# A change to a kernel

A Trainium2 kernel in raw Bass. Each change is traced through the code before it is run; then its result is given, and at the end why.

## The inputs

The reference program's inputs, by name, type and shape:

~~~text
x: float32 [64, 32, 128]
ctx_2048: float32 [64, 257, 256]
L0_xattn_w_qkv: float32 [384, 128]
L0_xattn_w_proj: float32 [128, 128]
L0_xattn_b_proj: float32 [128]
L0_attn_time_maa_x: float32 [1, 1, 128]
L0_attn_time_maa_w: float32 [1, 1, 128]
L0_attn_time_maa_k: float32 [1, 1, 128]
L0_attn_time_maa_v: float32 [1, 1, 128]
L0_attn_time_maa_r: float32 [1, 1, 128]
L0_attn_time_maa_g: float32 [1, 1, 128]
L0_attn_time_maa_w1: float32 [128, 160]
L0_attn_time_maa_w2: float32 [5, 32, 128]
L0_attn_time_decay: float32 [1, 1, 128]
L0_attn_time_decay_w1: float32 [128, 64]
L0_attn_time_decay_w2: float32 [64, 128]
L0_attn_time_faaaa: float32 [16, 8]
L0_attn_W_r: float32 [128, 128]
L0_attn_W_k: float32 [128, 128]
L0_attn_W_v: float32 [128, 128]
L0_attn_W_g: float32 [128, 128]
L0_attn_W_o: float32 [128, 128]
L0_attn_ln_w: float32 [128]
L0_attn_ln_b: float32 [128]
L0_ffn_gate_w: float32 [128, 8]
L0_ffn_Wg: float32 [8, 128, 352]
L0_ffn_Wu: float32 [8, 128, 352]
L0_ffn_Wd: float32 [8, 352, 128]
L0_ffn_Sg: float32 [128, 176]
L0_ffn_Su: float32 [128, 176]
L0_ffn_Sd: float32 [176, 128]
~~~

## The kernel

This version passes the check below. Parts that the changes do not touch are left out, as marked.

~~~python
from contextlib import ExitStack
import concourse.bass as bass
from concourse import mybir
F32 = mybir.dt.float32
F32R = mybir.dt.float32r
ALU = mybir.AluOpType
ACT = mybir.ActivationFunctionType
AX = mybir.AxisListType
P = 128
C = 128
B = 64
N = 32
NT = B * N // P
BLK = 512
NB = B * N // BLK
TPB = BLK // P
SPB = BLK // N
H = 16
D = C // H
G = 4
HG = H // G
NCTX = 257
KC = 2
KEYS = NCTX + N
LN_EPS = 1e-5
GN_EPS = 1e-5 * 64
TM = 32
TD = 64
# ... lines 29 to 34 stand in the diff
TIME_W_DMAS = 20
FFN_W_DMAS = 10
def expert_chunks(width):
    n = -(-width // P)
    size = -(-width // (16 * n)) * 16
    return [(s, min(size, width - s)) for s in range(0, width, size)]
def perceiver_layer(nc, t, out):
# ... lines 42 to 44 left out
    with ExitStack() as whole:
        def sem(name):
            return whole.enter_context(nc.semaphore(name))
        def sb(name, shape, scope=whole):
            return scope.enter_context(nc.sbuf_tensor(name, shape, F32))
        psum = whole.enter_context(nc.psum_tensor("psum", [P, 8, BLK], F32))
        bank = [psum[:, i, :] for i in range(8)]
        x_res = sb("x_res", [P, NT, C])
        x_cen = sb("x_cen", [P, NT, C])
        x_sq = sb("x_sq", [P, NT, C])
        ln_T = sb("ln_T", [P, B * N])
        ln_sum = sb("ln_sum", [P, NT])
        ln_negmean = sb("ln_negmean", [P, NT])
        ln_sqsum = sb("ln_sqsum", [P, NT])
        ln_var = sb("ln_var", [P, NT])
        ln_rstd = sb("ln_rstd", [P, NT])
        minus_half = sb("minus_half", [P, NT])
        ones = sb("ones", [P, G])
        ident = sb("ident", [P, P])
# ... lines 64 to 70 left out
        decay_w1 = sb("decay_w1", [P, TD])
        decay_w2 = sb("decay_w2", [TD, C])
        w_time = sb("w_time", [P, 5, C])
        param_rows = sb("param_rows", [NPAR, C])
# ... lines 75 to 81 stand in the diff
        s_time_w_in = sem("s_time_w_in")
        s_ffn_w_in = sem("s_ffn_w_in")
        s_x_in = [sem(f"s_x_in{i}") for i in range(NB)]
# ... lines 85 to 89 left out
        s_ln_var = sem("s_ln_var")
        s_ln_rstd = sem("s_ln_rstd")
        s_ln_norm = sem("s_ln_norm")
        s_ln_turned = sem("s_ln_turned")
        s_ln_T = sem("s_ln_T")
        s_const = sem("s_const")
        def ln_vector(v, which, x_ready=None):
            at = NB * which
            def centre(n):
                tiles = slice(TPB * n, TPB * n + TPB)
# ... lines 100 to 108 left out
            def variance(n):
                tiles = slice(TPB * n, TPB * n + TPB)
# ... lines 111 to 129 left out
        def ln_scalar_square(act, which, blocks):
            for n in blocks:
                tiles = slice(TPB * n, TPB * n + TPB)
                act.wait_ge(s_ln_cen, NB * which + n + 1)
                nc.scalar.activation(x_sq[:, tiles, :], x_cen[:, tiles, :], ACT.Square).then_inc(s_ln_sq, 1)
# ... lines 135 to 138 left out
        def ln_gpsimd(pool, which):
            for n in range(NB):
                tiles = slice(TPB * n, TPB * n + TPB)
                pool.wait_ge(s_ln_var, NB * which + n + 1)
                nc.gpsimd.tensor_tensor(ln_rstd[:, tiles], ln_var[:, tiles], minus_half[:, tiles],
                                        ALU.pow).then_inc(s_ln_rstd, 1)
        def ln_tensor(pe, which, banks):
            for n in range(NB):
                pe.wait_ge(s_ln_norm, NB * which + n + 1)
                if n >= 2:
                    pe.wait_ge(s_ln_T, NB * which + n - 1)
                for k in range(TPB):
                    last = pe.transpose(bank[banks[n % 2]][:, P * k:P * k + P], x_cen[:, TPB * n + k, :], ident[:])
                last.then_inc(s_ln_turned, 1)
        with ExitStack() as scope:
# ... lines 154 to 213 left out
            S_BANK = [(0, 1), (2, 3)]
            PT_BANK = [4, 5]
            KEY_BANK = bank[6]
# ... lines 217 to 234 left out
            def _(sp):
# ... lines 236 to 253 left out
                sp.dma_start(mix_w2[:], mix_w2_rows[0:4 * TM, :]).then_inc(s_time_w_in, 16)
                sp.dma_start(mix_w2_last[:], mix_w2_rows[4 * TM:5 * TM, :]).then_inc(s_time_w_in, 16)
                sp.dma_start(decay_w1[:], t["L0_attn_time_decay_w1"]).then_inc(s_time_w_in, 16)
                sp.dma_start(decay_w2[:], t["L0_attn_time_decay_w2"]).then_inc(s_time_w_in, 16)
                for k, name in enumerate(["W_r", "W_k", "W_v", "W_g", "W_o"]):
                    sp.dma_start(w_time[:, k, :], t["L0_attn_" + name]).then_inc(s_time_w_in, 16)
                for k, name in enumerate(["time_maa_x", "time_maa_w", "time_maa_k", "time_maa_v", "time_maa_r",
                                          "time_maa_g", "time_decay"]):
                    sp.dma_start(param_rows[k:k + 1, :], t["L0_attn_" + name].rearrange("a b c -> (a b) c")).then_inc(s_time_w_in, 16)
                sp.dma_start(param_rows[PAR_BONUS:PAR_BONUS + 1, :],
                             t["L0_attn_time_faaaa"].rearrange("(a h) d -> a (h d)", a=1)).then_inc(s_time_w_in, 16)
                for k, name in ((PAR_LN_W, "ln_w"), (PAR_LN_B, "ln_b")):
                    sp.dma_start(param_rows[k:k + 1, :], t["L0_attn_" + name].rearrange("(a c) -> a c", a=1)).then_inc(s_time_w_in, 16)
                def expert_weights(turn):
                    if turn == 1:
                        sp.dma_start(w_gate[:], t["L0_ffn_Wg"].rearrange("e h i -> h e i")).then_inc(s_ffn_w_in, 16)
                    elif turn == 2:
# ... lines 271 to 277 stand in the diff
                        sp.dma_start(ws_gate[:], t["L0_ffn_Sg"]).then_inc(s_ffn_w_in, 16)
                        sp.dma_start(ws_up[:], t["L0_ffn_Su"]).then_inc(s_ffn_w_in, 16)
                        for k, (start, size) in enumerate(expert_chunks(IS)):
                            sp.dma_start(ws_down[0:size, k, :], t["L0_ffn_Sd"][start:start + size, :]).then_inc(s_ffn_w_in, 16)
# ... lines 282 to 286 left out
                with sp.Fori(TURNS_WITH_WEIGHTS + 1, B // NSLOT) as turn:
# ... lines 288 to 290 left out
            def _(pool):
# ... lines 292 to 302 left out
                g.affine_select(out=ident[:], in_=ident[:], compare_op=ALU.not_equal, fill=1.0, base=0,
                                pattern=[[-1, P]], channel_multiplier=1)
                g.affine_select(out=head_of[:], in_=head_of[:], compare_op=ALU.is_ge, fill=0.0, base=0,
                                pattern=[[-D, H]], channel_multiplier=1)
                link(g.affine_select(out=quad_of[:], in_=quad_of[:], compare_op=ALU.is_ge, fill=0.0, base=0,
                                     pattern=[[-N, G]], channel_multiplier=1))
                g.affine_select(out=head_of[:], in_=head_of[:], compare_op=ALU.is_ge, fill=0.0, base=D - 1,
                                pattern=[[D, H]], channel_multiplier=-1)
# ... lines 311 to 355 left out
                def step(b, u):
                    if not first(b, 1):
                        pack_own(b - 1, (u + 1) % 2)
                    if not (isinstance(b, int) and b == B - 1):
                        ready_q(b + 1, (u + 1) % 2)
                    ready_v(b, u, u % 2)
                    if not first(b, 1):
                        spread(b - 1, (u + 1) % 2)
# ... lines 364 to 403 left out
                def step(b, u):
                    par = u % 2
                    keys_out(b, (u + 1) % 2, (u + 1) % 2, not first(b, 1),
                             not (isinstance(b, int) and b == B - 1))
                    for h in range(2):
                        act.wait_ge(s_max, 2 * b + (h + 1))
                        if h == 0 and not first(b, 2):
                            act.wait_ge(s_pT, 2 * b - 2)
                            act.wait_ge(s_probs_own, b - 1)
                            act.wait_ge(s_inv, b - 1)
                        for k in range(2):
                            gr = 2 * h + k
                            last = nc.scalar.activation(probs[:, par, gr, :], bank[S_BANK[h][k]][:, 0:KEYS], ACT.Exp,
                                                        bias=neg_max[:, par, gr:gr + 1],
                                                        accum_out=row_sum[:, par, gr:gr + 1])
                        last.then_inc(s_exp, 1)
# ... lines 420 to 585 left out
        w_split = {(name, part): whole.enter_context(nc.sbuf_tensor(f"{name}_{part}", shape, F32R))
                   for name, shape in (("gate", [P, E, I]), ("up", [P, E, I]), ("shared_gate", [P, IS]), ("shared_up", [P, IS]))
                   for part in ("high", "low")}
        s_w_high = sem("s_w_high")
        s_w_low = sem("s_w_low")
        def weight_parts(name, e):
            routed, shared = {"gate": (w_gate, ws_gate), "up": (w_up, ws_up)}[name]
            if e < E:
                return routed[:, e, :], w_split[name, "high"][:, e, :], w_split[name, "low"][:, e, :]
            return shared[:], w_split["shared_" + name, "high"][:], w_split["shared_" + name, "low"][:]
        splits = [(name, e) for e in range(E + 1) for name in ("gate", "up")]
        with ExitStack() as scope:
            def tile(name, shape):
                return sb(name, shape, scope)
# ... lines 600 to 613 left out
            key = tile("key", [P, 2, BLK])
            value = tile("value", [P, BLK])
            gate = tile("gate", [P, 2, BLK])
# ... lines 617 to 620 left out
            read = tile("read", [P, LAG + 1, BLK])
# ... lines 622 to 638 left out
            PROD, Y, POST = (4, 5), bank[6], bank[7]
# ... lines 640 to 871 left out
            def _(v):
                ln_vector(v, 1)
                v.wait_ge(s_params, 1)
                for s in order:
# ... lines 876 to 933 left out
                    elif s[0] == "mean":
# ... lines 935 to 939 left out
                        nc.vector.tensor_tensor(y_cen[:], y_sum[:], POST, ALU.subtract).then_inc(s_y_cen, 1)
                    elif s[0] in ("inverse0", "inverse1"):
                        half = int(s[0][-1])
                        part = slice(BLK // 2 * half, BLK // 2 * (half + 1))
# ... lines 944 to 946 left out
                        nc.vector.reciprocal(y_rstd[:, part], y_std[:, part]).then_inc(s_y_rstd, 1)
                    elif s[0] == "norm":
# ... lines 949 to 951 left out
                        nc.vector.tensor_tensor(y_norm[:], y_cen[:], y_rstd[:], ALU.mult).then_inc(s_y_norm, 1)
                    elif s[0] == "output":
                        v.wait_ge(s_out, n + 1)
# ... lines 955 to 1096 stand in the diff
                done = [0]
                def step(ins):
                    done[0] += 1
                    ins.then_inc(s_top, 1)
                    v.wait_ge(s_top, done[0])
# ... lines 1102 to 1156 stand in the diff
        'L0_attn_time_decay', 'L0_attn_time_decay_w1', 'L0_attn_time_decay_w2', 'L0_attn_time_faaaa',
        'L0_attn_W_r', 'L0_attn_W_k', 'L0_attn_W_v', 'L0_attn_W_g', 'L0_attn_W_o',
        'L0_attn_ln_w', 'L0_attn_ln_b', 'L0_ffn_gate_w', 'L0_ffn_Wg', 'L0_ffn_Wu', 'L0_ffn_Wd',
        'L0_ffn_Sg', 'L0_ffn_Su', 'L0_ffn_Sd']
def kernel(**inputs):
# ... lines 1162 to 1167 left out
    for name in _INS:
        a = _np.ascontiguousarray(inputs[name])
        arrays[f"in_{name}"] = a
        handles[name] = nc.dram_tensor(f"in_{name}", a.shape, _mybir.dt.from_np(a.dtype), kind="ExternalInput").ap()
    out = nc.dram_tensor("out_0", (B, N, C), F32, kind="ExternalOutput").ap()
# ... lines 1173 to 1175 left out
~~~

## The check

Each version is built for the chip and then run in the instruction-level simulator with its race detector on. The run must end, and the outputs must be finite and agree with the reference within bounds. A version can fail by a data race, a semaphore race, a deadlock, NaN or inf, wrong values, a read of memory that it has not written, or a refusal by the build. The simulator fills memory that was never written with NaN and refuses most reads of bytes that still belong to an earlier tile.

## Change 1, to the kernel above

~~~diff
--- before.py
+++ after.py
@@ -29,6 +29,11 @@
 E = 8
 I = 352
 IS = 176
+TOP = 2
+TOKENS = B * N
+SLOTS = P
+NTILE = (TOP * TOKENS + E * (SLOTS - 1)) // SLOTS
+DROW = 384
 PAR_X, PAR_W, PAR_K, PAR_V, PAR_R, PAR_G, PAR_DECAY, PAR_BONUS, PAR_LN_W, PAR_LN_B = range(10)
 NPAR = 10
 W_R, W_K, W_V, W_G, W_O = range(5)
@@ -75,7 +80,7 @@
         gate_w = sb("gate_w", [P, E])
         w_gate = sb("w_gate", [P, E, I])
         w_up = sb("w_up", [P, E, I])
-        w_down = sb("w_down", [P, E, len(expert_chunks(I)), C])
+        w_down = sb("w_down", [P, E * DROW])
         ws_gate = sb("ws_gate", [P, IS])
         ws_up = sb("ws_up", [P, IS])
         ws_down = sb("ws_down", [P, len(expert_chunks(IS)), C])
@@ -271,7 +276,7 @@
                         sp.dma_start(w_up[:], t["L0_ffn_Wu"].rearrange("e h i -> h e i")).then_inc(s_ffn_w_in, 16)
                     elif turn == 3:
                         for k, (start, size) in enumerate(expert_chunks(I)):
-                            sp.dma_start(w_down[0:size, :, k, :],
+                            sp.dma_start(w_down[:].rearrange("p (e k c) -> p e k c", e=E, c=C)[0:size, :, k, :],
                                          t["L0_ffn_Wd"][:, start:start + size, :].rearrange("e i c -> i e c")).then_inc(s_ffn_w_in, 16)
                     else:
                         sp.dma_start(gate_w[:], t["L0_ffn_gate_w"]).then_inc(s_ffn_w_in, 16)
@@ -955,142 +960,398 @@
                         tiles = slice(TPB * n, TPB * n + TPB)
                         nc.vector.tensor_tensor(x_res[:, tiles, :], x_res[:, tiles, :],
                                                 POST.rearrange("p (t c) -> p t c", c=C), ALU.add).then_inc(s_x2, 1)
+        w_flat = {key: w[:].rearrange("p e i -> p (e i)") for key, w in w_split.items() if key[0] in ("gate", "up")}
+        x_rows = nc.dram_tensor("x_rows", (TOKENS, C), F32, kind="Internal").ap()
+        y_rows = nc.dram_tensor("y_rows", (1 + TOP * TOKENS + NTILE * SLOTS, C), F32, kind="Internal").ap()
+        x_rows_tiles = x_rows.rearrange("(t p) c -> p t c", p=P)
+        y_rows_tiles = y_rows[1:1 + TOP * TOKENS, :].rearrange("(m t p) c -> p m t c", p=P, m=TOP)
         with ExitStack() as scope:
-            def tile(name, shape):
-                return sb(name, shape, scope)
-            logits = tile("logits", [P, NT, E])
+            def tile(name, shape, dtype=F32):
+                return scope.enter_context(nc.sbuf_tensor(name, shape, dtype))
+            NTK = TOP * NT
+            CHUNK = 8
+            NCHUNK = NTK // CHUNK
+            NXS = 8
+            NYS = 4
+            LEAD = 7
+            GROUP = 8
+            PIECES = expert_chunks(IS)
+            NPIECE = len(PIECES) * NB
+            DOWN = expert_chunks(I)
             rank = tile("rank", [P, E])
+            segment = tile("segment", [P, E, NT])
+            ahead = tile("ahead", [P, P])
+            all_ones = tile("all_ones", [P, P])
+            row_no = tile("row_no", [P, P])
+            tile_no = tile("tile_no", [P, NTILE])
+            tile_no_e = tile("tile_no_e", [1, NTILE, E])
+            token_no = tile("token_no", [P, NTK])
+            spare_row = tile("spare_row", [P, NTILE])
             best = tile("best", [P, NT])
             is_best = tile("is_best", [P, NT, E])
             best_rank = tile("best_rank", [P, NT])
-            first_hot = tile("first_hot", [P, NT, E])
+            hot = tile("hot", [P, TOP, NT, E])
             others = tile("others", [P, NT, E])
             second = tile("second", [P, NT])
             is_second = tile("is_second", [P, NT, E])
             second_rank = tile("second_rank", [P, NT])
-            second_hot = tile("second_hot", [P, NT, E])
             gap = tile("gap", [P, NT])
             gap_exp = tile("gap_exp", [P, NT])
             gap_den = tile("gap_den", [P, NT])
-            prob_first = tile("prob_first", [P, NT])
-            prob_second = tile("prob_second", [P, NT])
-            share_first = tile("share_first", [P, NT, E])
-            share_second = tile("share_second", [P, NT, E])
-            combine = tile("combine", [P, NT, E])
-            silu = tile("silu", [P, 2, BLK])
-            hidden = tile("hidden", [P, 2, len(expert_chunks(I)), BLK])
-            x_high = scope.enter_context(nc.sbuf_tensor("x_high", [P, B * N], F32R))
-            x_low = scope.enter_context(nc.sbuf_tensor("x_low", [P, B * N], F32R))
+            prob = tile("prob", [P, TOP, NT])
+            reach = tile("reach", [P, E, NT])
+            padded = tile("padded", [P, E], mybir.dt.int32)
+            tiles_of = tile("tiles_of", [P, E], mybir.dt.int32)
+            tiles_end = tile("tiles_end", [P, E])
+            base = tile("base", [P, E])
+            place = tile("place", [P, NT, E])
+            chosen = tile("chosen", [P, TOP, NT, E])
+            slot_no = tile("slot_no", [P, NTK], mybir.dt.int32)
+            slot_tile = tile("slot_tile", [P, NTK], mybir.dt.int32)
+            slot_row = tile("slot_row", [P, NTK], mybir.dt.int32)
+            tile_past = tile("tile_past", [1, NTILE, E])
+            tile_expert = tile("tile_expert", [1, NTILE])
+            tile_owner = tile("tile_owner", [1, 40], mybir.dt.int32)
+            row_hot = tile("row_hot", [P, NTK, P])
+            tile_hot, tile_token = [w_gate[:].rearrange("p e i -> p (e i)")[:, NTK * NTILE * k:NTK * NTILE * (k + 1)]
+                                    .rearrange("p (k t) -> p k t", t=NTILE) for k in range(2)]
+            is_spare = tile("is_spare", [P, NTILE])
+            spare_dest = tile("spare_dest", [P, NTILE])
+            token_int = tile("token_int", [P, NTILE], mybir.dt.int32)
+            source_row = tile("source_row", [P, NTILE], mybir.dt.int32)
+            dest_row = tile("dest_row", [P, NTILE], mybir.dt.uint32)
+            x_high = tile("x_high", [P, TOKENS], F32R)
+            x_low = tile("x_low", [P, TOKENS], F32R)
+            sh_silu = tile("sh_silu", [P, 2, BLK])
+            sh_up = tile("sh_up", [P, 2, BLK])
+            sh_hidden = tile("sh_hidden", [P, 2, len(PIECES), BLK])
+            sh_out = tile("sh_out", [P, 2, BLK])
+            xs = tile("xs", [P, NXS, C])
+            xs_high = tile("xs_high", [P, 2, P], F32R)
+            xs_low = tile("xs_low", [P, 2, P], F32R)
+            ex_silu = tile("ex_silu", [P, 2, I])
+            ex_hidden = tile("ex_hidden", [P, 2, I])
+            ex_hidden_T = tile("ex_hidden_T", [P, 2, len(DOWN) * P])
+            ys = tile("ys", [P, NYS, C])
+            y_in = row_hot[:].rearrange("p (n m t) c -> p n m t c", n=NB, m=TOP)
+            s_consts = sem("s_consts")
+            s_rows_out = sem("s_rows_out")
             s_x_high = sem("s_x_high")
             s_x_low = sem("s_x_low")
             s_logits = sem("s_logits")
-            s_logits_out = sem("s_logits_out")
-            s_rank = sem("s_rank")
             s_top = sem("s_top")
             s_gap_exp = sem("s_gap_exp")
-            s_up = sem("s_up")
-            s_silu = sem("s_silu")
-            s_hidden_done = sem("s_hidden_done")
-            s_down = sem("s_down")
-            s_acc = sem("s_acc")
+            s_counts = sem("s_counts")
+            s_one_hot = sem("s_one_hot")
+            s_tile_token = sem("s_tile_token")
+            s_inverse = sem("s_inverse")
+            s_sh_gate = sem("s_sh_gate")
+            s_sh_up = sem("s_sh_up")
+            s_sh_silu = sem("s_sh_silu")
+            s_sh_up_out = sem("s_sh_up_out")
+            s_sh_hidden = sem("s_sh_hidden")
+            s_sh_down = sem("s_sh_down")
+            s_sh_out = sem("s_sh_out")
+            s_sh_added = sem("s_sh_added")
+            s_xs = [sem(f"s_xs{i}") for i in range(NXS)]
+            s_ys = [sem(f"s_ys{i}") for i in range(NYS)]
+            s_xs_turned = sem("s_xs_turned")
+            s_xs_high = sem("s_xs_high")
+            s_xs_low = sem("s_xs_low")
+            s_ex_gate = sem("s_ex_gate")
+            s_ex_up = sem("s_ex_up")
+            s_ex_silu = sem("s_ex_silu")
+            s_ex_hidden = sem("s_ex_hidden")
+            s_ex_turned = sem("s_ex_turned")
+            s_ex_hidden_T = sem("s_ex_hidden_T")
+            s_ex_down = sem("s_ex_down")
+            s_ex_out = sem("s_ex_out")
+            s_y_in = [sem(f"s_y_in{n}") for n in range(NB)]
+            s_y_first = sem("s_y_first")
+            s_final = sem("s_final")
             s_stored = sem("s_stored")
-            GATE_BANK, UP_BANK, DOWN_BANK = (0, 1), (2, 3), (4, 5)
-            experts = [(e, expert_chunks(I)) for e in range(E)] + [(E, expert_chunks(IS))]
-            NEX = len(experts)
-            pieces = [(e, k, start, size) for e, chunks in experts for k, (start, size) in enumerate(chunks)]
-            NPIECE = len(pieces)
-            assert NPIECE % 2 == 0
-            last_piece = {e: q for q, (e, _, _, _) in enumerate(pieces)}
-            TOP_GAP = 9
-            def over_blocks(eng, body):
-                body(0)
-                with eng.Fori(1, NB) as n:
-                    body(n)
-            def later(n, q):
-                return q >= 2 or not isinstance(n, int)
+            LN_BANK = (6, 7)
+            SH_GATE, SH_UP, SH_DOWN = (0, 1), (2, 3), (4, 5)
+            LOGITS = bank[6][:, 0:NT * E].rearrange("p (t e) -> p t e", e=E)
+            BEFORE = bank[7][:, 0:NT * E].rearrange("p (t e) -> p t e", e=E)
+            TOTAL = bank[7][:, NT * E:2 * NT * E]
+            INVERSE = bank[6][:, 0:NTILE]
+            XT_BANK, G_BANK, U_BANK, HT_BANK, Y_BANK = (0, 1), (2, 3), (4, 5), bank[6], bank[7]
+            TOP_SECOND_HOT, TOP_GAP, TOP_PLACED, TOP_COLS, TOP_ROWS, TOP_PROB = 11, 12, 22, 25, 30, 33
             block = scope.enter_context(nc.Block())
             @block.sync
             def _(sp):
                 for n in range(NB):
-                    sp.wait_ge(s_acc, NEX * (n + 1))
                     tiles = slice(TPB * n, TPB * n + TPB)
+                    sp.wait_ge(s_ln_norm, NB * 2 + n + 1)
+                    sp.dma_start(x_rows_tiles[:, tiles, :], x_cen[:, tiles, :]).then_inc(s_rows_out, 16)
+                for i in range(NYS):
+                    sp.wait_ge(s_ys[i], 16 * len(range(i, NTILE, NYS)))
+                for n in range(NB):
+                    tiles = slice(TPB * n, TPB * n + TPB)
+                    sp.dma_start(y_in[:, n, 0], y_rows_tiles[:, 0, tiles, :]).then_inc(s_y_in[n], 16)
+                    sp.dma_start(y_in[:, n, 1], y_rows_tiles[:, 1, tiles, :]).then_inc(s_y_in[n], 16)
+                for n in range(NB):
+                    tiles = slice(TPB * n, TPB * n + TPB)
+                    sp.wait_ge(s_final, n + 1)
                     sp.dma_start(out_tiles[:, tiles, :], x_res[:, tiles, :]).then_inc(s_stored, 16)
                 sp.wait_ge(s_stored, 16 * NB)
             @block.gpsimd
             def _(pool):
-                for e in range(E):
-                    last = nc.gpsimd.memset(rank[:, e:e + 1], float(E - e))
-                last.then_inc(s_rank, 1)
-                ln_gpsimd(pool, 2)
-                for n in range(NB):
+                g = nc.gpsimd
+                def rstd(n):
+                    tiles = slice(TPB * n, TPB * n + TPB)
+                    pool.wait_ge(s_ln_var, NB * 2 + n + 1)
+                    g.tensor_tensor(ln_rstd[:, tiles], ln_var[:, tiles], minus_half[:, tiles], ALU.pow).then_inc(s_ln_rstd, 1)
+                def low_part(n):
                     cols = slice(BLK * n, BLK * n + BLK)
                     pool.wait_ge(s_ln_T, 2 * NB + n + 1)
                     pool.wait_ge(s_x_high, n + 1)
-                    nc.gpsimd.tensor_tensor(x_low[:, cols], ln_T[:, cols], x_high[:, cols].bitcast(F32),
-                                            ALU.subtract).then_inc(s_x_low, 1)
+                    g.tensor_tensor(x_low[:, cols], ln_T[:, cols], x_high[:, cols].bitcast(F32), ALU.subtract).then_inc(s_x_low, 1)
+                def shared_hidden(n):
+                    if n >= 2:
+                        pool.wait_ge(s_sh_down, n - 1)
+                    for k, (start, size) in enumerate(PIECES):
+                        q = len(PIECES) * n + k
+                        pool.wait_ge(s_sh_silu, q + 1)
+                        pool.wait_ge(s_sh_up_out, q + 1)
+                        g.tensor_tensor(sh_hidden[0:size, n % 2, k, :], sh_silu[0:size, q % 2, :], sh_up[0:size, q % 2, :],
+                                        ALU.mult).then_inc(s_sh_hidden, 1)
+                def shared_add(n):
+                    tiles = slice(TPB * n, TPB * n + TPB)
+                    pool.wait_ge(s_sh_out, n + 1)
+                    g.tensor_tensor(x_res[:, tiles, :], x_res[:, tiles, :],
+                                    sh_out[:, n % 2, :].rearrange("p (t c) -> p t c", c=C), ALU.add).then_inc(s_sh_added, 1)
+                for e in range(E):
+                    g.memset(rank[:, e:e + 1], float(E - e))
+                g.memset(segment[:], 1.0)
+                g.memset(all_ones[:], 1.0)
+                g.memset(ahead[:], -1.0)
+                g.iota(row_no[:], [[1, P]], 0, 0, allow_small_or_imprecise_dtypes=True)
+                g.iota(tile_no[:], [[1, NTILE]], 0, 0, allow_small_or_imprecise_dtypes=True)
+                g.iota(tile_no_e[:], [[1, NTILE], [0, E]], 0, 0, allow_small_or_imprecise_dtypes=True)
+                g.iota(token_no[:], [[P, NTK]], 1, 1, allow_small_or_imprecise_dtypes=True)
+                g.iota(spare_row[:], [[SLOTS, NTILE]], 1 + TOP * TOKENS, 1, allow_small_or_imprecise_dtypes=True).then_inc(s_consts, 1)
+                pool.wait_ge(s_consts, 1)
+                g.memset(segment[:, :, 0:1], 0.0)
+                g.affine_select(out=ahead[:], in_=ahead[:], compare_op=ALU.is_ge, fill=0.0, base=0,
+                                pattern=[[-1, P]], channel_multiplier=1).then_inc(s_consts, 1)
+                rstd(0)
+                rstd(1)
+                low_part(0)
+                rstd(2)
+                low_part(1)
+                rstd(3)
+                low_part(2)
+                shared_hidden(0)
+                low_part(3)
+                for n in range(1, NB):
+                    shared_hidden(n)
+                def gather(i):
+                    slot = i % NXS
+                    if i >= NXS:
+                        pool.wait_ge(s_xs_turned, i - NXS + 1)
+                    g.indirect_dma_start(xs[:, slot, :], None, x_rows,
+                                         bass.IndirectOffsetOnAxis(ap=source_row[:, i:i + 1].bitcast(mybir.dt.uint32), axis=0)).then_inc(s_xs[slot], 16)
+                def scatter(i):
+                    slot = i % NYS
+                    pool.wait_ge(s_ex_out, i + 1)
+                    g.indirect_dma_start(y_rows, bass.IndirectOffsetOnAxis(ap=dest_row[:, i:i + 1], axis=0),
+                                         ys[:, slot, :], None).then_inc(s_ys[slot], 16)
+                pool.wait_ge(s_rows_out, 16 * NB)
+                pool.wait_ge(s_top, TOP_ROWS)
+                for i in range(NTILE + LEAD):
+                    if i < NTILE:
+                        gather(i)
+                    if 0 < i <= NB:
+                        shared_add(i - 1)
+                    if i >= LEAD:
+                        scatter(i - LEAD)
             @block.scalar
             def _(act):
-                ln_scalar_square(act, 2, range(NB - 1))
-                for n in range(NB):
-                    if n == 1:
-                        ln_scalar_square(act, 2, [NB - 1])
+                def evacuate(n):
                     cols = slice(BLK * n, BLK * n + BLK)
                     act.wait_ge(s_ln_turned, NB * 2 + n + 1)
-                    nc.scalar.copy(x_high[:, cols], bank[(6, 7)[n % 2]][:]).then_inc(s_x_high, 1)
-                    nc.scalar.copy(ln_T[:, cols], bank[(6, 7)[n % 2]][:]).then_inc(s_ln_T, 1)
-                act.wait_ge(s_logits, 1)
-                nc.scalar.copy(logits[:].rearrange("p t e -> p (t e)"), bank[6][:, 0:NT * E]).then_inc(s_logits_out, 1)
-                act.wait_ge(s_top, TOP_GAP)
-                nc.scalar.activation(gap_exp[:], gap[:], ACT.Exp).then_inc(s_gap_exp, 1)
-                def body(n):
-                    for q, (e, k, start, size) in enumerate(pieces):
-                        act.wait_ge(s_up, NPIECE * n + (q + 1))
-                        if later(n, q):
-                            act.wait_ge(s_hidden_done, NPIECE * n + (q - 1))
-                        nc.scalar.activation(silu[0:size, q % 2, :], bank[GATE_BANK[q % 2]][0:size], ACT.Silu).then_inc(s_silu, 1)
-                over_blocks(act, body)
+                    nc.scalar.copy(x_high[:, cols], bank[LN_BANK[n % 2]][:]).then_inc(s_x_high, 1)
+                    nc.scalar.copy(ln_T[:, cols], bank[LN_BANK[n % 2]][:]).then_inc(s_ln_T, 1)
+                def shared_parts(n):
+                    for k, (start, size) in enumerate(PIECES):
+                        q = len(PIECES) * n + k
+                        if q >= 2:
+                            act.wait_ge(s_sh_hidden, q - 1)
+                        act.wait_ge(s_sh_gate, q + 1)
+                        nc.scalar.activation(sh_silu[0:size, q % 2, :], bank[SH_GATE[q % 2]][0:size], ACT.Silu).then_inc(s_sh_silu, 1)
+                        act.wait_ge(s_sh_up, q + 1)
+                        nc.scalar.copy(sh_up[0:size, q % 2, :], bank[SH_UP[q % 2]][0:size]).then_inc(s_sh_up_out, 1)
+                def shared_out(n):
+                    act.wait_ge(s_sh_down, n + 1)
+                    if n >= 2:
+                        act.wait_ge(s_sh_added, n - 1)
+                    nc.scalar.copy(sh_out[:, n % 2, :], bank[SH_DOWN[n % 2]][:]).then_inc(s_sh_out, 1)
+                ln_scalar_square(act, 2, range(NB - 1))
+                evacuate(0)
+                ln_scalar_square(act, 2, [NB - 1])
+                evacuate(1)
+                shared_parts(0)
+                evacuate(2)
+                evacuate(3)
+                shared_parts(1)
+                shared_parts(2)
+                shared_out(0)
+                shared_out(1)
+                shared_parts(3)
+                def high_part(i):
+                    act.wait_ge(s_xs_turned, i + 1)
+                    if i >= 2:
+                        act.wait_ge(s_ex_up, i - 1)
+                    nc.scalar.copy(xs_high[:, i % 2, :], bank[XT_BANK[i % 2]][:, 0:P]).then_inc(s_xs_high, 1)
+                def silu(i):
+                    act.wait_ge(s_ex_gate, i + 1)
+                    if i >= 2:
+                        act.wait_ge(s_ex_hidden, i - 1)
+                    nc.scalar.activation(ex_silu[:, i % 2, :], bank[G_BANK[i % 2]][:, 0:I], ACT.Silu).then_inc(s_ex_silu, 1)
+                def hidden_T(i):
+                    act.wait_ge(s_ex_turned, i + 1)
+                    if i >= 2:
+                        act.wait_ge(s_ex_down, i - 1)
+                    nc.scalar.copy(ex_hidden_T[:, i % 2, 0:2 * P], HT_BANK[:, 0:2 * P])
+                    nc.scalar.copy(ex_hidden_T[0:DOWN[2][1], i % 2, 2 * P:3 * P],
+                                   HT_BANK[0:DOWN[2][1], 2 * P:3 * P]).then_inc(s_ex_hidden_T, 1)
+                high_part(0)
+                shared_out(2)
+                shared_out(3)
+                for i in range(NTILE + 1):
+                    if i + 1 < NTILE:
+                        high_part(i + 1)
+                    if i < NTILE:
+                        silu(i)
+                    if i:
+                        hidden_T(i - 1)
+                    if i == 1:
+                        act.wait_ge(s_top, TOP_GAP)
+                        nc.scalar.activation(gap_exp[:], gap[:], ACT.Exp).then_inc(s_gap_exp, 1)
             @block.tensor
             def _(pe):
-                ln_tensor(pe, 2, (6, 7))
-                pe.wait_ge(s_ln_T, 3 * NB)
-                for k in range(NT):
-                    last = pe.matmul(bank[6][:, E * k:E * k + E], ln_T[:, P * k:P * k + P], gate_w[:], start=True, stop=True)
-                last.then_inc(s_logits, 1)
                 pe.wait_ge(s_ffn_w_in, 16 * FFN_W_DMAS)
-                pe.wait_ge(s_x_high, NB)
-                pe.wait_ge(s_x_low, NB)
                 pe.wait_ge(s_w_high, len(splits))
                 pe.wait_ge(s_w_low, len(splits))
-                def split_product(out, name, e, start, size, n):
-                    exact, high, low = weight_parts(name, e)
-                    cols = bass.ds(n * BLK, BLK)
+                def turn_rows(n):
+                    pe.wait_ge(s_ln_norm, NB * 2 + n + 1)
+                    if n >= 2:
+                        pe.wait_ge(s_ln_T, NB * 2 + n - 1)
+                    for k in range(TPB):
+                        last = pe.transpose(bank[LN_BANK[n % 2]][:, P * k:P * k + P], x_cen[:, TPB * n + k, :], ident[:])
+                    last.then_inc(s_ln_turned, 1)
+                def shared_product(out, name, start, size, n):
+                    _, high, low = weight_parts(name, E)
+                    cols = slice(BLK * n, BLK * n + BLK)
                     pe.matmul(out, high[:, start:start + size], x_high[:, cols], start=True, stop=False)
                     pe.matmul(out, high[:, start:start + size], x_low[:, cols], start=False, stop=False)
                     return pe.matmul(out, low[:, start:start + size], x_high[:, cols], start=False, stop=True)
-                def down(n, e, chunks):
-                    pe.wait_ge(s_hidden_done, NPIECE * n + (last_piece[e] + 1))
-                    if later(n, e):
-                        pe.wait_ge(s_acc, NEX * n + (e - 1))
+                def shared_up(n):
+                    pe.wait_ge(s_x_low, n + 1)
+                    for k, (start, size) in enumerate(PIECES):
+                        q = len(PIECES) * n + k
+                        if q >= 2:
+                            pe.wait_ge(s_sh_silu, q - 1)
+                        shared_product(bank[SH_GATE[q % 2]][0:size], "gate", start, size, n).then_inc(s_sh_gate, 1)
+                        if q >= 2:
+                            pe.wait_ge(s_sh_up_out, q - 1)
+                        shared_product(bank[SH_UP[q % 2]][0:size], "up", start, size, n).then_inc(s_sh_up, 1)
+                def shared_down(n):
+                    pe.wait_ge(s_sh_hidden, len(PIECES) * (n + 1))
+                    if n >= 2:
+                        pe.wait_ge(s_sh_out, n - 1)
                     for k in range(TPB):
-                        for c, (start, size) in enumerate(chunks):
-                            w = w_down[0:size, e, c, :] if e < E else ws_down[0:size, c, :]
-                            last = pe.matmul(bank[DOWN_BANK[e % 2]][:, C * k:C * k + C],
-                                             hidden[0:size, e % 2, c, P * k:P * k + P], w,
-                                             start=(c == 0), stop=(c == len(chunks) - 1))
-                    last.then_inc(s_down, 1)
-                def body(n):
-                    for e, chunks in experts:
-                        for q, (e_, k, start, size) in enumerate(pieces):
-                            if e_ != e:
-                                continue
-                            if later(n, q):
-                                pe.wait_ge(s_hidden_done, NPIECE * n + (q - 1))
-                            split_product(bank[GATE_BANK[q % 2]][0:size], "gate", e, start, size, n)
-                            split_product(bank[UP_BANK[q % 2]][0:size], "up", e, start, size, n).then_inc(s_up, 1)
-                        if e:
-                            down(n, *experts[e - 1])
-                    down(n, *experts[-1])
-                over_blocks(pe, body)
+                        for c, (start, size) in enumerate(PIECES):
+                            last = pe.matmul(bank[SH_DOWN[n % 2]][:, C * k:C * k + C], sh_hidden[0:size, n % 2, c, P * k:P * k + P],
+                                             ws_down[0:size, c, :], start=(c == 0), stop=(c == len(PIECES) - 1))
+                    last.then_inc(s_sh_down, 1)
+                turn_rows(0)
+                turn_rows(1)
+                shared_up(0)
+                turn_rows(2)
+                turn_rows(3)
+                pe.wait_ge(s_ln_T, 3 * NB)
+                for k in range(NT):
+                    last = pe.matmul(LOGITS[:, k, :], ln_T[:, P * k:P * k + P], gate_w[:], start=True, stop=True)
+                last.then_inc(s_logits, 1)
+                shared_up(1)
+                shared_up(2)
+                shared_down(0)
+                shared_down(1)
+                pe.wait_ge(s_consts, 2)
+                pe.wait_ge(s_top, TOP_SECOND_HOT)
+                for m in range(TOP):
+                    pe.matmul(BEFORE.rearrange("p t e -> p (t e)"), ahead[:], hot[:, m].rearrange("p t e -> p (t e)"),
+                              start=(m == 0), stop=(m == TOP - 1))
+                for m in range(TOP):
+                    last = pe.matmul(TOTAL, all_ones[:], hot[:, m].rearrange("p t e -> p e t"),
+                                     start=(m == 0), stop=(m == TOP - 1))
+                last.then_inc(s_counts, 1)
+                shared_up(3)
+                shared_down(2)
+                for c in range(NCHUNK):
+                    pe.wait_ge(s_one_hot, 2 * c + 2)
+                    pe.wait_ge(s_tile_token, c + 1)
+                    for k in range(CHUNK * c, CHUNK * c + CHUNK):
+                        last = pe.matmul(INVERSE, row_hot[:, k, :], tile_token[:, k, :], start=(k == 0), stop=(k == NTK - 1))
+                last.then_inc(s_inverse, 1)
+                shared_down(3)
+                def owners(first):
+                    return nc.values_load_multi_w_load_instructions(
+                        tile_owner[0:1, first:min(first + GROUP, NTILE)], engines=(mybir.EngineType.PE,), min_val=0, max_val=E - 1,
+                        skip_runtime_bounds_check_because="a sum of at most E - 1 ones, clamped")[1]
+                def turn_slots(i):
+                    pe.wait_ge(s_xs[i % NXS], 16 * (i // NXS + 1))
+                    if i >= 2:
+                        pe.wait_ge(s_xs_low, i - 1)
+                    pe.transpose(bank[XT_BANK[i % 2]][:, 0:P], xs[:, i % NXS, :], ident[:]).then_inc(s_xs_turned, 1)
+                def expert_product(out, name, i, col):
+                    cols = bass.ds(col, I)
+                    pe.matmul(out, xs_high[:, i % 2, :], w_flat[name, "high"][:, cols], start=True, stop=False)
+                    pe.matmul(out, xs_high[:, i % 2, :], w_flat[name, "low"][:, cols], start=False, stop=False)
+                    return pe.matmul(out, xs_low[:, i % 2, :], w_flat[name, "high"][:, cols], start=False, stop=True)
+                def expert_up(i, col):
+                    pe.wait_ge(s_xs_low, i + 1)
+                    if i >= 2:
+                        pe.wait_ge(s_ex_silu, i - 1)
+                    expert_product(bank[G_BANK[i % 2]][:, 0:I], "gate", i, col).then_inc(s_ex_gate, 1)
+                    if i >= 2:
+                        pe.wait_ge(s_ex_hidden, i - 1)
+                    expert_product(bank[U_BANK[i % 2]][:, 0:I], "up", i, col).then_inc(s_ex_up, 1)
+                def turn_hidden(i):
+                    pe.wait_ge(s_ex_hidden, i + 1)
+                    if i:
+                        pe.wait_ge(s_ex_hidden_T, i)
+                    for c, (start, size) in enumerate(DOWN):
+                        last = pe.transpose(HT_BANK[0:size, P * c:P * c + P], ex_hidden[:, i % 2, start:start + size], ident[:])
+                    last.then_inc(s_ex_turned, 1)
+                def expert_down(i, col):
+                    pe.wait_ge(s_ex_hidden_T, i + 1)
+                    if i:
+                        pe.wait_ge(s_ex_out, i)
+                    for c, (start, size) in enumerate(DOWN):
+                        last = pe.matmul(Y_BANK[:, 0:C], ex_hidden_T[0:size, i % 2, P * c:P * c + P],
+                                         w_down[0:size, bass.ds(col + C * c, C)], start=(c == 0), stop=(c == len(DOWN) - 1))
+                    last.then_inc(s_ex_down, 1)
+                pe.wait_ge(s_top, TOP_COLS)
+                pe.wait_ge(s_sh_added, NB - 2)
+                turn_slots(0)
+                owner = []
+                for i in range(NTILE + 2):
+                    if i % GROUP == 0 and i < NTILE:
+                        owner += owners(i)
+                    if i + 1 < NTILE:
+                        turn_slots(i + 1)
+                    if i < NTILE:
+                        if i == 0:
+                            pe.wait_ge(s_sh_out, NB)
+                        expert_up(i, owner[i] * I)
+                    if 0 < i <= NTILE:
+                        turn_hidden(i - 1)
+                    if i >= 2:
+                        expert_down(i - 2, owner[i - 2] * DROW)
             @block.vector
             def _(v):
                 ln_vector(v, 2)
@@ -1102,55 +1363,107 @@
                 def over_experts(a):
                     return a[:].unsqueeze(2).broadcast_to([P, NT, E])
                 ranks = rank[:].unsqueeze(1).broadcast_to([P, NT, E])
-                v.wait_ge(s_logits_out, 1)
-                v.wait_ge(s_rank, 1)
-                step(nc.vector.tensor_reduce(best[:], logits[:], AX.X, ALU.max))
-                step(nc.vector.tensor_tensor(is_best[:], logits[:], over_experts(best), ALU.is_equal))
+                v.wait_ge(s_consts, 2)
+                v.wait_ge(s_logits, 1)
+                step(nc.vector.tensor_reduce(best[:], LOGITS, AX.X, ALU.max))
+                step(nc.vector.tensor_tensor(is_best[:], LOGITS, over_experts(best), ALU.is_equal))
                 step(nc.vector.tensor_tensor(is_best[:], is_best[:], ranks, ALU.mult))
                 step(nc.vector.tensor_reduce(best_rank[:], is_best[:], AX.X, ALU.max))
-                step(nc.vector.tensor_tensor(first_hot[:], is_best[:], over_experts(best_rank), ALU.is_equal))
-                step(nc.vector.scalar_tensor_tensor(others[:], first_hot[:], -3e38, logits[:], ALU.mult, ALU.add))
+                step(nc.vector.tensor_tensor(hot[:, 0], is_best[:], over_experts(best_rank), ALU.is_equal))
+                step(nc.vector.scalar_tensor_tensor(others[:], hot[:, 0], -3e38, LOGITS, ALU.mult, ALU.add))
                 step(nc.vector.tensor_reduce(second[:], others[:], AX.X, ALU.max))
                 step(nc.vector.tensor_tensor(is_second[:], others[:], over_experts(second), ALU.is_equal))
-                step(nc.vector.tensor_tensor(gap[:], second[:], best[:], ALU.subtract))
                 step(nc.vector.tensor_tensor(is_second[:], is_second[:], ranks, ALU.mult))
                 step(nc.vector.tensor_reduce(second_rank[:], is_second[:], AX.X, ALU.max))
-                step(nc.vector.tensor_tensor(second_hot[:], is_second[:], over_experts(second_rank), ALU.is_equal))
-                v.wait_ge(s_gap_exp, 1)
-                step(nc.vector.tensor_scalar(gap_den[:], gap_exp[:], 1.0, None, ALU.add))
-                step(nc.vector.reciprocal(prob_first[:], gap_den[:]))
-                step(nc.vector.tensor_tensor(prob_second[:], gap_exp[:], prob_first[:], ALU.mult))
-                step(nc.vector.tensor_tensor(share_first[:], first_hot[:], over_experts(prob_first), ALU.mult))
-                step(nc.vector.tensor_tensor(share_second[:], second_hot[:], over_experts(prob_second), ALU.mult))
-                step(nc.vector.tensor_tensor(combine[:], share_first[:], share_second[:], ALU.add))
-                def accumulate(n, e):
-                    v.wait_ge(s_down, NEX * n + (e + 1))
-                    if not (isinstance(n, int) and e == 0):
-                        v.wait_ge(s_acc, NEX * n + e)
-                    out_bank = bank[DOWN_BANK[e % 2]]
-                    if e < E:
-                        for k in range(TPB):
-                            row = x_res[:, bass.ds(n * TPB + k, 1), :].rearrange("p a c -> p (a c)")
-                            share = combine[:, bass.ds(n * TPB + k, 1), e:e + 1].rearrange("p a e -> p (a e)")
-                            last = nc.vector.scalar_tensor_tensor(row, out_bank[:, C * k:C * k + C], share, row, ALU.mult, ALU.add)
-                    else:
-                        rows = x_res[:, bass.ds(n * TPB, TPB), :]
-                        last = nc.vector.tensor_tensor(rows, out_bank.rearrange("p (t c) -> p t c", c=C), rows, ALU.add)
-                    last.then_inc(s_acc, 1)
-                def body(n):
-                    for e, chunks in experts:
-                        for q, (e_, k, start, size) in enumerate(pieces):
-                            if e_ != e:
-                                continue
-                            v.wait_ge(s_silu, NPIECE * n + (q + 1))
-                            if k == 0 and later(n, e):
-                                v.wait_ge(s_down, NEX * n + (e - 1))
-                            nc.vector.tensor_tensor(hidden[0:size, e % 2, k, :], silu[0:size, q % 2, :],
-                                                    bank[UP_BANK[q % 2]][0:size], ALU.mult).then_inc(s_hidden_done, 1)
-                        if e:
-                            accumulate(n, e - 1)
-                    accumulate(n, E)
-                over_blocks(v, body)
+                step(nc.vector.tensor_tensor(hot[:, 1], is_second[:], over_experts(second_rank), ALU.is_equal))
+                assert done[0] == TOP_SECOND_HOT
+                step(nc.vector.tensor_tensor(gap[:], second[:], best[:], ALU.subtract))
+                assert done[0] == TOP_GAP
+                v.wait_ge(s_counts, 1)
+                step(nc.vector.tensor_tensor_scan(reach[:].rearrange("p e t -> p (e t)"), segment[:].rearrange("p e t -> p (e t)"),
+                                                  TOTAL, 0.0, ALU.mult, ALU.add))
+                step(nc.vector.tensor_scalar(padded[:], reach[:, :, NT - 1], float(SLOTS - 1), None, ALU.add))
+                step(nc.vector.tensor_scalar(tiles_of[:], padded[:], 7, None, ALU.arith_shift_right))
+                step(nc.vector.tensor_tensor_scan(tiles_end[:], all_ones[:, 0:E], tiles_of[:], 0.0, ALU.mult, ALU.add))
+                step(nc.vector.tensor_tensor(base[:], tiles_end[:], tiles_of[:], ALU.subtract))
+                step(nc.vector.scalar_tensor_tensor(place[:], base[:].unsqueeze(1).broadcast_to([P, NT, E]), float(SLOTS),
+                                                    reach[:].rearrange("p e t -> p t e"), ALU.mult, ALU.add))
+                step(nc.vector.tensor_tensor(place[:], place[:], BEFORE, ALU.add))
+                step(nc.vector.tensor_tensor(chosen[:], hot[:], place[:].unsqueeze(1).broadcast_to([P, TOP, NT, E]), ALU.mult))
+                step(nc.vector.tensor_reduce(slot_no[:], chosen[:].rearrange("p m t e -> p (m t) e"), AX.X, ALU.max))
+                nc.vector.tensor_scalar(slot_row[:], slot_no[:], SLOTS - 1, None, ALU.bitwise_and)
+                step(nc.vector.tensor_scalar(slot_tile[:], slot_no[:], 7, None, ALU.arith_shift_right))
+                assert done[0] == TOP_PLACED
+                for c in range(NCHUNK):
+                    k = slice(CHUNK * c, CHUNK * c + CHUNK)
+                    nc.vector.tensor_tensor(tile_hot[:, k, :], tile_no[:].unsqueeze(1).broadcast_to([P, CHUNK, NTILE]),
+                                            slot_tile[:, k].unsqueeze(2).broadcast_to([P, CHUNK, NTILE]),
+                                            ALU.is_equal).then_inc(s_one_hot, 1)
+                    nc.vector.tensor_tensor(row_hot[:, k, :], row_no[:].unsqueeze(1).broadcast_to([P, CHUNK, P]),
+                                            slot_row[:, k].unsqueeze(2).broadcast_to([P, CHUNK, P]),
+                                            ALU.is_equal).then_inc(s_one_hot, 1)
+                    v.wait_ge(s_one_hot, 2 * c + 1)
+                    nc.vector.tensor_tensor(tile_token[:, k, :], tile_hot[:, k, :],
+                                            token_no[:, k].unsqueeze(2).broadcast_to([P, CHUNK, NTILE]),
+                                            ALU.mult).then_inc(s_tile_token, 1)
+                step(nc.vector.tensor_tensor(tile_past[:], tiles_end[0:1, :].unsqueeze(1).broadcast_to([1, NTILE, E]),
+                                             tile_no_e[:], ALU.is_le))
+                step(nc.vector.tensor_reduce(tile_expert[:], tile_past[:], AX.X, ALU.add))
+                step(nc.vector.tensor_scalar(tile_owner[:, 0:NTILE], tile_expert[:], float(E - 1), None, ALU.min))
+                assert done[0] == TOP_COLS
+                v.wait_ge(s_inverse, 1)
+                step(nc.vector.tensor_scalar(token_int[:], INVERSE, -1.0, None, ALU.add))
+                step(nc.vector.tensor_scalar(source_row[:], token_int[:], TOKENS - 1, None, ALU.bitwise_and))
+                step(nc.vector.tensor_scalar(is_spare[:], INVERSE, 0.0, None, ALU.is_equal))
+                step(nc.vector.tensor_tensor(spare_dest[:], is_spare[:], spare_row[:], ALU.mult))
+                step(nc.vector.tensor_tensor(dest_row[:], spare_dest[:], INVERSE, ALU.add))
+                assert done[0] == TOP_ROWS
+                def low_part(i):
+                    v.wait_ge(s_xs_high, i + 1)
+                    if i >= 2:
+                        v.wait_ge(s_ex_up, i - 1)
+                    nc.vector.tensor_tensor(xs_low[:, i % 2, :], bank[XT_BANK[i % 2]][:, 0:P], xs_high[:, i % 2, :].bitcast(F32),
+                                            ALU.subtract).then_inc(s_xs_low, 1)
+                def hidden(i):
+                    v.wait_ge(s_ex_silu, i + 1)
+                    v.wait_ge(s_ex_up, i + 1)
+                    if i >= 2:
+                        v.wait_ge(s_ex_turned, i - 1)
+                    nc.vector.tensor_tensor(ex_hidden[:, i % 2, :], ex_silu[:, i % 2, :], bank[U_BANK[i % 2]][:, 0:I],
+                                            ALU.mult).then_inc(s_ex_hidden, 1)
+                def down_out(i):
+                    v.wait_ge(s_ex_down, i + 1)
+                    if i >= NYS:
+                        v.wait_ge(s_ys[i % NYS], 16 * (i // NYS))
+                    nc.vector.tensor_copy(ys[:, i % NYS, :], Y_BANK[:, 0:C]).then_inc(s_ex_out, 1)
+                low_part(0)
+                for i in range(NTILE + 2):
+                    if i + 1 < NTILE:
+                        low_part(i + 1)
+                    if i < NTILE:
+                        hidden(i)
+                    if i >= 2:
+                        down_out(i - 2)
+                    if i == 3:
+                        v.wait_ge(s_gap_exp, 1)
+                        step(nc.vector.tensor_scalar(gap_den[:], gap_exp[:], 1.0, None, ALU.add))
+                        step(nc.vector.reciprocal(prob[:, 0], gap_den[:]))
+                        step(nc.vector.tensor_tensor(prob[:, 1], gap_exp[:], prob[:, 0], ALU.mult))
+                        assert done[0] == TOP_PROB
+                v.wait_ge(s_sh_added, NB)
+                for n in range(NB):
+                    v.wait_ge(s_y_in[n], 32)
+                    for k in range(TPB):
+                        row = x_res[:, TPB * n + k, :]
+                        last = nc.vector.scalar_tensor_tensor(row, y_in[:, n, 0, k, :], prob[:, 0, TPB * n + k:TPB * n + k + 1],
+                                                              row, ALU.mult, ALU.add)
+                    last.then_inc(s_y_first, 1)
+                    v.wait_ge(s_y_first, n + 1)
+                    for k in range(TPB):
+                        row = x_res[:, TPB * n + k, :]
+                        last = nc.vector.scalar_tensor_tensor(row, y_in[:, n, 1, k, :], prob[:, 1, TPB * n + k:TPB * n + k + 1],
+                                                              row, ALU.mult, ALU.add)
+                    last.then_inc(s_final, 1)
 _INS = ['x', 'ctx_2048', 'L0_xattn_w_qkv', 'L0_xattn_w_proj', 'L0_xattn_b_proj',
         'L0_attn_time_maa_x', 'L0_attn_time_maa_w', 'L0_attn_time_maa_k', 'L0_attn_time_maa_v',
         'L0_attn_time_maa_r', 'L0_attn_time_maa_g', 'L0_attn_time_maa_w1', 'L0_attn_time_maa_w2',
~~~

### Trace

1. Hunks. (a) New constants: `TOP`=2, `TOKENS`=2048, `SLOTS`=128, `NTILE`=(4096+1016)//128=39, `DROW`=384. (b) `w_down` becomes flat [128, 3072]. (c) Its DMA goes through a 4-D view; the count on `s_ffn_w_in` is unchanged. (d) The FFN phase is rewritten: DRAM `x_rows`, `y_rows`; routing tiles; `tile_hot`/`tile_token` alias `w_gate`; `y_in` aliases `row_hot`; all 8 banks reassigned; indirect DMAs on GpSimd; register column offsets on TensorE. (e) The VectorE program: top-2, placement, expert loop, final adds.

2. `w_down`: `expert_chunks(352)` gives sizes 128, 128, 96, so 3×128=384=`DROW`; same bytes as before. `expert_chunks(176)` gives 96, 80; 8 pieces in all.

3. SBUF growth. Added per partition: `row_hot` 16 KiB, `sh_*` 4+4+8+4=20 KiB, `xs` 4, `xs_high`/`xs_low` 2, `ex_silu`+`ex_hidden` 5.5, `ex_hidden_T` 3, `ys` 2, small tiles about 9: some 61 KiB. Removed: `silu` 4, `hidden` 12, about 3 small. The net is about 42 KiB. Printed persistent tiles: 32+34 (weights)+47 (`w_split`)+about 7 = 120; with the added 61, `x_high`/`x_low` 16 and about 2 of small tiles kept, the total is near 200 KiB of about 208. Lines 64 to 70 are left out, so the sum cannot be closed.

4. GpSimd constants: `s_consts` reaches 1 on the last iota, the engine waits for it before `memset(segment[:, :, 0:1])` and `affine_select` of `ahead`, then 2. VectorE and TensorE both wait for 2. Ordered.

5. Start of phase, deadlock test. `shared_up(0)` needs `s_x_low`≥1; `low_part(0)` needs `evacuate(0)` only. `rstd(2)`, `rstd(3)` sit behind `low_part(0)`, `low_part(1)`, which need `turn_rows(0)`, `turn_rows(1)`, hence norms 0 and 1. The order inside `ln_vector` is left out; a cycle cannot be shown from printed lines. ScalarE runs `shared_parts(0)` before `evacuate(2)`, matching `shared_up(0)` before `turn_rows(2)`.

6. Banks 6 and 7. `LOGITS` is written after `s_ln_T`≥12, incremented by the last copy of `evacuate(3)`. `BEFORE`/`TOTAL` (bank 7, columns 0:128 and 128:256) follow `s_top`≥11; the groups run one after the other, and the Trainium skill's "PSUM — Partial Sum Buffer" states that a group's first matmul clears bits, not data, so `BEFORE` survives. `INVERSE` overwrites `LOGITS` after `s_one_hot`≥2, later than step 6, the last `LOGITS` read. `turn_hidden(0)` writes bank 6 after `s_ex_hidden`≥1, which VectorE raises after steps 26 and 28 have been waited on. Closed.

7. Step counts: 11, 12, then nine steps to 21 plus `slot_tile` gives 22; 25; 30; 33. All asserts hold. `slot_row` has no increment of its own; it is covered only through the increment of the following VectorE instruction, waited on at 22 before `row_hot` reads it.

8. Alias on `w_gate`: 2×32×39=2496 ≤ 2816 columns. Do the splits still read it? VectorE writes it after `s_logits`≥1, and TensorE raised that after `s_w_high` and `s_w_low` reached `len(splits)`. Ordered through the chain.

9. Indices. `ahead` is −1 where p≥j, so `BEFORE`[j] is minus the count over partitions ≥ j. `reach` is the inclusive count over t, so `reach`+`BEFORE` is the number of earlier choices: a 0-based rank. `slot_no`=128·base+rank; the max over experts keeps it, also at 0. `token_no`=1+128k+p, from 1 to 4096, matches `y_rows[1+...]` read as (m t p). Empty slots: −1 & 2047=2047, in range; spare destination 4097+128·38+127=9088 < 9089 rows. Integer tiles feed fp32 operations with exact values below 2^24; shifts and masks are int32 to int32.

10. Hand-over of banks 0 to 5. Could `turn_slots(0)` write bank 0 under the Silu of q=6, or `turn_slots(1)` bank 1 under q=7? `shared_down(3)` waited `s_sh_hidden`≥8, which follows every Silu and up copy. Banks 4, 5: `expert_up(0)` waits `s_sh_out`≥4. Closed.

11. Deadlock around `sh_out`. `shared_down(2)` needs `s_sh_out`≥1: ScalarE's `shared_out(0)` needs only `s_sh_down`≥1; `shared_hidden(2)` needs the same. `shared_hidden(3)` needs `shared_down(1)`. GpSimd then gathers 0 and 1, adds 0, gathers 2, adds 1: `s_sh_added`=2 releases TensorE, `turn_slots(0)`, `high_part(0)`, `shared_out(2)` (needs 1), `shared_out(3)` (needs 2), adds 2 and 3. No cycle.

12. Expert loop progress. GpSimd i=7: gather 7, scatter(0) needs `down_out(0)`, TensorE trip 2, needing slots up to 3: issued. i=8: gather 8 needs `s_xs_turned`≥1. Trip j needs gather j+1; scatter(i−7) needs trip i−5, hence gather i−4. `down_out(4)` needs scatter(0), already issued. ScalarE: trip i needs `turn_hidden(i−1)`, issued in TensorE trip i after `expert_up(i)`. The Exp at i=1 needs `s_top`≥12. Last trips: 39 gives `turn_hidden(38)`, 40 gives `expert_down(38)`.

13. Buffer reuse. Bank XT: `turn_slots(i)` waits `s_xs_low`≥i−1, and the low part waited on the high copy, so ScalarE and VectorE never read the bank together. `xs_high`/`xs_low`: `s_ex_up`≥i−1. `ex_silu`: `s_ex_hidden`≥i−1. `ex_hidden`: `s_ex_turned`≥i−1. Bank 6: `s_ex_hidden_T`≥i. Bank 7: `s_ex_out`≥i. `hidden_T` copies only rows 0:96 of the third chunk, the rows written. `sh_out`, `sh_silu`, `sh_hidden` all have matching waits.

14. DMA semaphores. `s_xs[slot]`: gather 8 issues after `s_xs_turned`≥1, which follows the wait for 16; one in flight per slot. `s_ys[slot]`: scatter(4) follows `s_ex_out`≥5, which follows `s_ys[0]`≥16. SyncE waits 160, 160, 160, 144. `s_y_in[n]` is waited at the full 32; `s_rows_out` at the full 64. `y_in` overwrites `row_hot` after all scatters, long after `s_inverse`.

15. Scatters against each other. scatter(0) and scatter(1) both name all of `y_rows` as destination, on different semaphores. scatter(1) waits `s_ex_out`≥2 only; `down_out(1)` has no `s_ys` wait since 1<4. Nothing orders the two; the Trainium skill's "DMA: Bandwidth & Descriptors" states that DMAs on one queue are not ordered. The rows are disjoint by step 9: each token number occurs once, spare rows are distinct per tile and partition. So no byte is written twice; a report arises only if the detector counts the whole declared tensor, and on that the Trainium skill does not say.

16. Operand legality. `expert_product` now puts `F32R` data stationary and uses a register-offset moving operand of 352 columns, within one bank. VectorE operations take at most one PSUM input (`LOGITS`, `TOTAL`, `BEFORE`, `INVERSE`). GpSimd touches only SBUF. `TOTAL` reads `hot` permuted along free dims only. About 39 owner values are loaded into TensorE registers in groups of 8, after `s_top`≥25; the register budget is not printed. About 45 new semaphores join an unknown count against the 256 on the core, of which some are reserved.

17. Weighing. No fault is certain from the printed lines. The open risks in order of meeting: build refusal (space, registers, integer outputs, dynamic `F32R` operands), then the unordered scatters of step 15. The riskiest new access is the indirect scatter into `y_rows`, closed by the unique rows from `dest_row[:], spare_dest[:], INVERSE, ALU.add` and by SyncE's full `s_ys[i]` waits before the read-back. The forecast is a pass, with modest confidence.

Verdict before the run: it passes the check (chance of passing: 50 in 100).

### Result

The version passed the check. It also gave the right result on a Trainium2 chip.

## Why change 1 passed

A near version read memory that it had not written, or went out of bounds:

~~~text
RuntimeError: Attempt to read data for sbuf tensor tile_owner (id: 127) accessed memory that's potentially conflicting with
  - diff (line 54, 
~~~

From that version to this one:

~~~diff
--- before.py
+++ after.py
@@ -1301,5 +1301,5 @@
                 def owners(first):
                     return nc.values_load_multi_w_load_instructions(
-                        tile_owner[0:1, first:first + GROUP], engines=(mybir.EngineType.PE,), min_val=0, max_val=E - 1,
+                        tile_owner[0:1, first:min(first + GROUP, NTILE)], engines=(mybir.EngineType.PE,), min_val=0, max_val=E - 1,
                         skip_runtime_bounds_check_because="a sum of at most E - 1 ones, clamped")[1]
                 def turn_slots(i):
~~~

The tightest place is the load of expert numbers into TensorE registers. `tile_owner` is declared `[1, 40]`, but its one writer, `tensor_scalar(tile_owner[:, 0:NTILE], tile_expert[:], float(E - 1), None, ALU.min)`, fills columns 0 to 38, since `NTILE` is 39. `owners(i)` is called at i = 0, 8, 16, 24 and 32. The bound `min(first + GROUP, NTILE)` makes the last load 32:39, seven columns, all written before `pe.wait_ge(s_top, TOP_COLS)` passes at 25.

The near version loaded `first:first + GROUP`, which is 32:40 for the last group. That slice lies inside the tile, but column 39 has no writer. The message names a read of `tile_owner` that is "potentially conflicting with" `diff`; the four bytes likely still belonged to that earlier tile. The deciding rule is the check's: the simulator refuses most reads of bytes that still belong to an earlier tile. It does not come from a skill page.

The loop uses `owner[0]` to `owner[38]` only, so the fortieth value would go unused; no chip run of the near version is printed. The unordered scatters into `y_rows` write distinct rows through `dest_row`; this version gave the right result on a chip.

The trace in hindsight. Steps 9 to 15 decided it: unique rows, matched waits, no cycle. The trace never tested who writes `tile_owner`, the access on which the near version failed. Step 16 says "in groups of 8"; the loads are four of 8 and one of 7, and that short last group is what keeps the read legal. Step 16's "GpSimd touches only SBUF" holds for its compute instructions only: the indirect DMAs it issues also address `x_rows` and `y_rows` in DRAM. Step 6 lists `INVERSE` reads 26 and 28 and omits 30, which is also waited on. Steps 3 and 5 rested on left-out lines, step 16 on unprinted budgets. The result settles space, registers, semaphores, operand legality and the scatters of step 15.

To carry over. When a tile is declared wider than the range its writer fills and is read in fixed-size groups, run the last group with real numbers and compare its upper bound with the written range, not with the tile's shape.
